# Graph planning prologue spread over more engines: block edge counts on ScalarE, layer-norm statistics inside the one-hot loop, attention weight columns built in the GCN phase, and a small reorder of TensorE work in the GAT loop

A Trainium2 kernel in raw Bass, reviewed for correctness before it was run.

## The reference

~~~python
import numpy as np
import jax
import jax.numpy as jnp
def _softmax(x, axis=-1):
    return jax.nn.softmax(x, axis=axis)
def _gelu(x):
    return jax.nn.gelu(x, approximate=True)
def _silu(x):
    return jax.nn.silu(x)
def _sigmoid(x):
    return jax.nn.sigmoid(x)
def _layernorm(x, axis=-1, eps=1e-05):
    m = jnp.mean(x, axis=axis, keepdims=True)
    v = jnp.var(x, axis=axis, keepdims=True)
    return (x - m) / jnp.sqrt(v + eps)
def _scatter_add(tgt, idx, src, axis=0):
    return tgt.at[idx].add(src)
def _segment_sum(src, seg, n):
    return jax.ops.segment_sum(src, seg, n)
kernel_name = 'mk_gnn_preln_d2_gnn_r32_25fcbc'
def setup_inputs(seed: int=0):
    np.random.seed(seed)
    _w = jnp.asarray
    def _rec_inputs():
        import jax
        import jax.numpy as jnp
        _gk = jax.random.key(seed)
        x = 0.0001963 + 1 * jax.random.normal(jax.random.fold_in(_gk, 1), (3125, 256), jnp.float32)
        _s = jax.random.randint(jax.random.fold_in(_gk, 2), (25000,), 0, 3125, jnp.int32)
        _d = jax.random.randint(jax.random.fold_in(_gk, 3), (25000,), 0, 3125, jnp.int32)
        _loop = jnp.arange(3125, dtype=jnp.int32)
        src = jnp.concatenate([_s, _d, _loop])
        dst = jnp.concatenate([_d, _s, _loop])
        _o = jnp.argsort(dst, stable=True)
        src = src[_o]
        dst = dst[_o]
        return (x, src, dst)
    x, src, dst = _rec_inputs()
    def _L0_gnn_setup():
        import jax, jax.numpy as jnp
        import numpy as np
        N_NODES = 3125
        N_EDGES = 10000
        DIM = 256
        def _graph_conv(src, dst, h, W, b):
            ones = jnp.ones((src.shape[0],), dtype=h.dtype)
            out_deg = jnp.clip(jax.ops.segment_sum(ones, src, num_segments=N_NODES), 1.0)
            in_deg = jnp.clip(jax.ops.segment_sum(ones, dst, num_segments=N_NODES), 1.0)
            h = h * (out_deg ** (-0.5))[:, None]
            agg = jax.ops.segment_sum(h[src], dst, num_segments=N_NODES)
            agg = agg * (in_deg ** (-0.5))[:, None]
            return agg @ W + b
        key = jax.random.key(seed)
        ks = jax.random.split(key, 7)
        src = jax.random.randint(ks[0], (N_EDGES,), 0, N_NODES, dtype=jnp.int32)
        dst = jax.random.randint(ks[1], (N_EDGES,), 0, N_NODES, dtype=jnp.int32)
        node_feature = jax.random.normal(ks[2], (N_NODES, DIM), dtype=jnp.float32)
        s = 1.0 / np.sqrt(DIM)
        W1 = jax.random.normal(ks[3], (DIM, DIM), dtype=jnp.float32) * s
        b1 = jnp.zeros((DIM,), dtype=jnp.float32)
        W2 = jax.random.normal(ks[4], (DIM, DIM), dtype=jnp.float32) * s
        b2 = jnp.zeros((DIM,), dtype=jnp.float32)
        return {'src': src, 'dst': dst, 'node_feature': node_feature, 'W1': W1, 'b1': b1, 'W2': W2, 'b2': b2}
    _L0_gnn_all = _L0_gnn_setup()
    _L0_gnn_in = {k: v for k, v in _L0_gnn_all.items() if k in ('W1', 'b1', 'W2', 'b2')}
    del _L0_gnn_all
    def _L1_gnn_setup():
        import jax, jax.numpy as jnp
        import numpy as np
        N = 50000
        E = 15625
        CH = 256
        H1, C1 = (4, 64)
        H2, C2 = (8, 32)
        CONCAT = H1 * C1 + H2 * C2
        def _layer_norm(x, gamma, beta, eps=1e-05):
            mu = jnp.mean(x, axis=-1, keepdims=True)
            var = jnp.var(x, axis=-1, keepdims=True)
            return (x - mu) * jax.lax.rsqrt(var + eps) * gamma + beta
        def _gat_conv(x, src, dst, W, a_src, a_dst, bias, heads, out_ch, n_nodes):
            h = (x @ W).reshape(n_nodes, heads, out_ch)
            alpha_s = jnp.einsum('nhc,hc->nh', h, a_src)
            alpha_d = jnp.einsum('nhc,hc->nh', h, a_dst)
            e = jax.nn.leaky_relu(alpha_s[src] + alpha_d[dst], negative_slope=0.2)
            m = jax.ops.segment_max(e, dst, num_segments=n_nodes)
            ex = jnp.exp(e - m[dst])
            denom = jax.ops.segment_sum(ex, dst, num_segments=n_nodes)
            a = ex / (denom[dst] + 1e-16)
            msg = h[src] * a[:, :, None]
            out = jax.ops.segment_sum(msg, dst, num_segments=n_nodes)
            return out.reshape(n_nodes, heads * out_ch) + bias
        key = jax.random.key(seed)
        ks = jax.random.split(key, 16)
        s = 0.05
        x = jax.random.normal(ks[0], (N, CH), dtype=jnp.float32)
        edge_index = jax.random.randint(ks[1], (2, E), 0, N, dtype=jnp.int64)
        return {'x': x, 'edge_index': edge_index, 'gamma': jnp.ones((CH,), jnp.float32), 'beta': jnp.zeros((CH,), jnp.float32), 'W1': jax.random.normal(ks[2], (CH, H1 * C1), jnp.float32) * s, 'a_src1': jax.random.normal(ks[3], (H1, C1), jnp.float32) * s, 'a_dst1': jax.random.normal(ks[4], (H1, C1), jnp.float32) * s, 'b1': jnp.zeros((H1 * C1,), jnp.float32), 'W2': jax.random.normal(ks[5], (CH, H2 * C2), jnp.float32) * s, 'a_src2': jax.random.normal(ks[6], (H2, C2), jnp.float32) * s, 'a_dst2': jax.random.normal(ks[7], (H2, C2), jnp.float32) * s, 'b2': jnp.zeros((H2 * C2,), jnp.float32), 'Wu': jax.random.normal(ks[8], (CONCAT, CH), jnp.float32) * s, 'bu': jnp.zeros((CH,), jnp.float32)}
    _L1_gnn_all = _L1_gnn_setup()
    _L1_gnn_in = {k: v for k, v in _L1_gnn_all.items() if k in ('gamma', 'beta', 'W1', 'a_src1', 'a_dst1', 'b1', 'W2', 'a_src2', 'a_dst2', 'b2', 'Wu', 'bu')}
    del _L1_gnn_all
    return {'x': x, 'src': src, 'dst': dst, 'L0_gnn_W1': _L0_gnn_in['W1'], 'L0_gnn_b1': _L0_gnn_in['b1'], 'L0_gnn_W2': _L0_gnn_in['W2'], 'L0_gnn_b2': _L0_gnn_in['b2'], 'L1_gnn_gamma': _L1_gnn_in['gamma'], 'L1_gnn_beta': _L1_gnn_in['beta'], 'L1_gnn_W1': _L1_gnn_in['W1'], 'L1_gnn_a_src1': _L1_gnn_in['a_src1'], 'L1_gnn_a_dst1': _L1_gnn_in['a_dst1'], 'L1_gnn_b1': _L1_gnn_in['b1'], 'L1_gnn_W2': _L1_gnn_in['W2'], 'L1_gnn_a_src2': _L1_gnn_in['a_src2'], 'L1_gnn_a_dst2': _L1_gnn_in['a_dst2'], 'L1_gnn_b2': _L1_gnn_in['b2'], 'L1_gnn_Wu': _L1_gnn_in['Wu'], 'L1_gnn_bu': _L1_gnn_in['bu']}
def reference(x, src, dst, L0_gnn_W1, L0_gnn_b1, L0_gnn_W2, L0_gnn_b2, L1_gnn_gamma, L1_gnn_beta, L1_gnn_W1, L1_gnn_a_src1, L1_gnn_a_dst1, L1_gnn_b1, L1_gnn_W2, L1_gnn_a_src2, L1_gnn_a_dst2, L1_gnn_b2, L1_gnn_Wu, L1_gnn_bu):
    import jax
    import jax.numpy as jnp
    def _L0_gnn_ref(src, dst, node_feature, W1, b1, W2, b2):
        import jax, jax.numpy as jnp
        import numpy as np
        N_NODES = 3125
        N_EDGES = 10000
        DIM = 256
        def _graph_conv(src, dst, h, W, b):
            ones = jnp.ones((src.shape[0],), dtype=h.dtype)
            out_deg = jnp.clip(jax.ops.segment_sum(ones, src, num_segments=N_NODES), 1.0)
            in_deg = jnp.clip(jax.ops.segment_sum(ones, dst, num_segments=N_NODES), 1.0)
            h = h * (out_deg ** (-0.5))[:, None]
            agg = jax.ops.segment_sum(h[src], dst, num_segments=N_NODES)
            agg = agg * (in_deg ** (-0.5))[:, None]
            return agg @ W + b
        h = _graph_conv(src, dst, node_feature, W1, b1)
        h = _graph_conv(src, dst, jax.nn.relu(h), W2, b2)
        return jax.nn.relu(h)
    def _L1_gnn_ref(x, edge_index, gamma, beta, W1, a_src1, a_dst1, b1, W2, a_src2, a_dst2, b2, Wu, bu):
        import jax, jax.numpy as jnp
        import numpy as np
        N = 50000
        E = 15625
        CH = 256
        H1, C1 = (4, 64)
        H2, C2 = (8, 32)
        CONCAT = H1 * C1 + H2 * C2
        def _layer_norm(x, gamma, beta, eps=1e-05):
            mu = jnp.mean(x, axis=-1, keepdims=True)
            var = jnp.var(x, axis=-1, keepdims=True)
            return (x - mu) * jax.lax.rsqrt(var + eps) * gamma + beta
        def _gat_conv(x, src, dst, W, a_src, a_dst, bias, heads, out_ch, n_nodes):
            h = (x @ W).reshape(n_nodes, heads, out_ch)
            alpha_s = jnp.einsum('nhc,hc->nh', h, a_src)
            alpha_d = jnp.einsum('nhc,hc->nh', h, a_dst)
            e = jax.nn.leaky_relu(alpha_s[src] + alpha_d[dst], negative_slope=0.2)
            m = jax.ops.segment_max(e, dst, num_segments=n_nodes)
            ex = jnp.exp(e - m[dst])
            denom = jax.ops.segment_sum(ex, dst, num_segments=n_nodes)
            a = ex / (denom[dst] + 1e-16)
            msg = h[src] * a[:, :, None]
            out = jax.ops.segment_sum(msg, dst, num_segments=n_nodes)
            return out.reshape(n_nodes, heads * out_ch) + bias
        n = x.shape[0]
        loop = jnp.arange(n, dtype=edge_index.dtype)
        src = jnp.concatenate([edge_index[0], loop])
        dst = jnp.concatenate([edge_index[1], loop])
        residual = x
        x_norm = _layer_norm(x, gamma, beta)
        out1 = _gat_conv(x_norm, src, dst, W1, a_src1, a_dst1, b1, H1, C1, n)
        out2 = _gat_conv(x_norm, src, dst, W2, a_src2, a_dst2, b2, H2, C2, n)
        x_cat = jax.nn.elu(jnp.concatenate([out1, out2], axis=-1))
        unified = x_cat @ Wu + bu
        return residual + unified
    edge_index = jnp.stack([src, dst])
    h = jnp.maximum(_layernorm(x, axis=-1), 0.0)
    x = x + _L0_gnn_ref(src, dst, h, L0_gnn_W1, L0_gnn_b1, L0_gnn_W2, L0_gnn_b2)
    h = jnp.maximum(_layernorm(x, axis=-1), 0.0)
    x = x + _L1_gnn_ref(h, edge_index, L1_gnn_gamma, L1_gnn_beta, L1_gnn_W1, L1_gnn_a_src1, L1_gnn_a_dst1, L1_gnn_b1, L1_gnn_W2, L1_gnn_a_src2, L1_gnn_a_dst2, L1_gnn_b2, L1_gnn_Wu, L1_gnn_bu)
    return x
_drawn_inputs = setup_inputs
def setup_inputs(seed=0):
    import zlib
    import numpy as np
    out = dict(_drawn_inputs(seed))
    spreads = {'L0_gnn_b1': (0.0, 0.1),
     'L0_gnn_b2': (0.0, 0.1),
     'L1_gnn_gamma': (1.0, 0.2),
     'L1_gnn_beta': (0.0, 0.1),
     'L1_gnn_b1': (0.0, 0.1),
     'L1_gnn_b2': (0.0, 0.1),
     'L1_gnn_bu': (0.0, 0.1)}
    factors = {'L1_gnn_a_src1': 2.817,
     'L1_gnn_a_dst1': 7.07,
     'L1_gnn_a_src2': 3.093,
     'L1_gnn_a_dst2': 8.0}
    for name, (base, spread) in spreads.items():
        noise = np.random.default_rng([zlib.crc32(name.encode()), seed]).standard_normal(out[name].shape)
        drawn = base * np.exp(spread * noise) if base else spread * noise
        out[name] = jnp.asarray(drawn.astype(out[name].dtype))
    for name, factor in factors.items():
        out[name] = (out[name] * factor).astype(out[name].dtype)
    return out
~~~

## The kernel before

This version passed the check below.

Parts that the change does not touch are left out, as marked.

~~~python
import concourse.bass as bass
from concourse import mybir
from contextlib import ExitStack
F32 = mybir.dt.float32
BF16 = mybir.dt.bfloat16
I32 = mybir.dt.int32
ALU = mybir.AluOpType
ACT = mybir.ActivationFunctionType
AX = mybir.AxisListType
N = 3125
E = 53125
D = 256
BP = 125
BLOCKS = N // BP
P = 128
TILES = 18
HALF = TILES // 2
CAP = P * TILES
UNROLL = 5
SLOTS = 5
AHEAD = 4
PARTS = 9
MAXCH = -(-(BLOCKS + E // CAP) // UNROLL) * UNROLL
NCH = MAXCH + AHEAD
EC = E // BP
H1, C1, H2, C2 = 4, 64, 8, 32
HW = 32
HEADS = 2 * D // HW
ROW3 = 2 * D + HEADS
SIDE = HEADS + D
WC = 2 * D + 2 * HEADS
EPS = 1e-5
BIG = 1e30
ROUND = 1.5 * 2 ** 23
class Chain:
    def __init__(self, eng, sem, base=0):
        self.eng, self.sem, self.base, self.n = eng, sem, base, 0
    def step(self, ins):
        self.n += 1
        ins.then_inc(self.sem, 1)
        self.eng.wait_ge(self.sem, self.base + self.n)
def gnn(nc, x, src, dst, gw1, gb1, gw2, gb2, gamma, beta, aw1, as1, ad1, ab1, aw2, as2, ad2, ab2,
        wu, bu, out):
    ctx = ExitStack()
    with ctx:
        def sb(name, shape, dt=F32):
            return ctx.enter_context(nc.sbuf_tensor(name, shape, dt))
        def sem(name):
            return ctx.enter_context(nc.semaphore(name))
        def dram(name, shape, dt=F32):
            return nc.dram_tensor(name, shape, dt, kind="Internal").ap()
# ... lines 52 to 56 left out
        side_d = dram("side", [N, SIDE])
        ident = sb("ident", [P, P])
        ones = sb("ones", [P, P])
        iota_v = sb("iota_v", [P, BP])
        ring = sb("ring", [P, SLOTS, HALF * ROW3])
        hot = sb("hot", [P, SLOTS, HALF, BP])
        idx = sb("idx", [P, UNROLL, TILES], I32)
        dwin = sb("dwin", [P, UNROLL, TILES + 2], I32)
        cb = sb("cb", [P, UNROLL, 2])
        sout_c = sb("sout_c", [P, UNROLL])
        wg = sb("wg", [P, 2, 2, D])
        bg = sb("bg", [P, 2, D])
        wcat = sb("wcat", [P, 2, WC])
        wu_s = sb("wu_s", [P, 4, D])
        gam = sb("gam", [P, D])
        bet = sb("bet", [P, D])
        bu_s = sb("bu_s", [P, D])
        abT = sb("abT", [P, 4])
        dwf = sb("dwf", [P, TILES + 2])
        pb = [ctx.enter_context(nc.psum_tensor(f"bank{i}", [P, 512], F32)) for i in range(8)]
        s_const = sem("s_const")
        s_ld = sem("s_ld")
        s_x = sem("s_x")
        s_w = sem("s_w")
        s_pad = sem("s_pad")
        s_dve = sem("s_dve")
        s_h1 = sem("s_h1")
        s_hm = sem("s_hm")
        s_cnt = sem("s_cnt")
        s_sc = sem("s_sc")
        s_sq = sem("s_sq")
        s_rt = sem("s_rt")
        s_t1 = sem("s_t1")
        s_plan = sem("s_plan")
        s_pd = sem("s_pd")
        s_go = [sem(f"s_go{i}") for i in range(3)]
        s_st1 = sem("s_st1")
        s_gate = sem("s_gate")
        NOWHERE = 1 << 20
        plan_i = sb("plan_i", [1, 2, NCH], I32)
        niter_i = sb("niter_i", [1, 2], I32)
        class Phase:
            def __init__(self, i):
                self.i = i
                self.rec = [sem(f"rec{i}_{u}") for u in range(UNROLL)]
                self.rows = [sem(f"rows{i}_{s}") for s in range(SLOTS)]
                self.hot = sem(f"hot{i}")
                self.used = sem(f"used{i}")
                self.acc = sem(f"acc{i}")
                self.z = sem(f"z{i}")
                self.t = sem(f"t{i}")
                self.fin = sem(f"fin{i}")
                self.st = sem(f"st{i}")
                self.free = sem(f"free{i}")
                self.dve = sem(f"dve{i}")
# ... lines 112 to 116 left out
        NREC = [4, 4, 5]
        phase_a = ExitStack()
        def sa(name, shape, dt=F32):
            return phase_a.enter_context(nc.sbuf_tensor(name, shape, dt))
        with phase_a:
            src_i = sa("src_i", [BP, EC], I32)
            dst_i = sa("dst_i", [BP, EC], I32)
            src_f = sa("src_f", [BP, EC])
            low_f = sa("low_f", [BP, EC])
            low_b = sa("low_b", [BP, EC], BF16)
            high_b = sa("high_b", [BP, EC], BF16)
            dst_f = sa("dst_f", [BP, EC])
            junk = sa("junk", [BP, EC])
            x_all = ring[0:BP, :, :].rearrange("p s n -> p (s n)")[:, 0:BLOCKS * D].rearrange(
                "p (b d) -> p b d", d=D)
            PC = EC // 25
            iota_r = sa("iota_r", [BP, BP, PC], BF16)
            oh_lo = sa("oh_lo", [BP, 2, BP, PC], BF16)
            oh_hi = sa("oh_hi", [BP, 2, BLOCKS, PC], BF16)
            stats = sa("stats", [BP, BLOCKS, 6])
            mv = sa("mv", [BP, BLOCKS, 2])
            rstd = sa("rstd", [BP, BLOCKS])
            sout = sa("sout", [BP, BLOCKS])
            sc1 = sa("sc1", [BP, BLOCKS])
            nb1 = sa("nb1", [BP, BLOCKS])
            cnt = sa("cnt", [BP, BLOCKS])
            pad_i = sa("pad_i", [1, 2, CAP + 2], I32)
            row = sa("row", [1, 8, BLOCKS + 1])
            grid = sa("grid", [1, NCH * BLOCKS])
            iotas = sa("iotas", [1, NCH * BLOCKS])
            pl = sa("pl", [1, 4, NCH])
            plan_f = sa("plan_f", [1, NCH, 2])
            arow = sa("arow", [P, 2, 2 * D])
            prod = hot[:].rearrange("p s j v -> p (s j v)")[:, 0:4 * D].rearrange("p (s n) -> p s n", s=2)
            with nc.Block() as block:
                @block.sync
                def _(sp):
                    sp.dma_start(src_i[:], src.rearrange("(p c) -> p c", p=BP)).then_inc(s_ld, 16)
                    sp.dma_start(dst_i[:], dst.rearrange("(p c) -> p c", p=BP)).then_inc(s_ld, 16)
                    sp.dma_start(x_all, x.rearrange("(b p) d -> p b d", p=BP)).then_inc(s_x, 16)
                    sp.dma_start(src_lin[0:E].rearrange("(p c) -> p c", p=BP),
                                 src.rearrange("(p c) -> p c", p=BP)).then_inc(s_pad, 16)
                    sp.dma_start(dst_lin[1:1 + E].rearrange("(p c) -> p c", p=BP),
                                 dst.rearrange("(p c) -> p c", p=BP)).then_inc(s_pad, 16)
                    sp.wait_ge(s_const, 1)
                    sp.dma_start(src_lin[E:E + CAP].unsqueeze(0), pad_i[:, 0, 0:CAP]).then_inc(s_pad, 16)
                    sp.dma_start(dst_lin[1 + E:E + CAP + 2].unsqueeze(0),
                                 pad_i[:, 1, 0:CAP + 1]).then_inc(s_pad, 16)
                    sp.dma_start(dst_lin[0:1].unsqueeze(0), pad_i[:, 1, 0:1]).then_inc(s_pad, 16)
                    for w, l in ((gw1, 0), (gw2, 1)):
                        sp.dma_start(wg[:, l], w.rearrange("(c p) n -> p c n", p=P)).then_inc(s_w, 16)
                    sp.dma_start(wcat[:, :, 0:D], aw1.rearrange("(c p) n -> p c n", p=P)).then_inc(s_w, 16)
                    sp.dma_start(wcat[:, :, D:2 * D], aw2.rearrange("(c p) n -> p c n", p=P)).then_inc(s_w, 16)
                    sp.dma_start(wu_s[:], wu.rearrange("(c p) n -> p c n", p=P)).then_inc(s_w, 16)
                    for to, of in ((bg[:, 0], gb1), (bg[:, 1], gb2), (gam[:], gamma), (bet[:], beta),
                                   (bu_s[:], bu),
                                   (arow[:, 0, 0:D], as1.rearrange("h c -> (h c)")),
                                   (arow[:, 0, D:2 * D], as2.rearrange("h c -> (h c)")),
                                   (arow[:, 1, 0:D], ad1.rearrange("h c -> (h c)")),
                                   (arow[:, 1, D:2 * D], ad2.rearrange("h c -> (h c)"))):
                        sp.dma_start(to, of.partition_broadcast(P)).then_inc(s_w, 16)
                    with nc.allow_non_contiguous_dma(reason="biases with features on partitions, once"):
                        sp.dma_start(abT[:, 0:2], ab1.rearrange("(c p) -> p c", p=P)).then_inc(s_w, 16)
                        sp.dma_start(abT[:, 2:4], ab2.rearrange("(c p) -> p c", p=P)).then_inc(s_w, 16)
                    sp.wait_ge(s_plan, 1)
                    sp.dma_start(plan_d.unsqueeze(0), plan_f[:]).then_inc(s_pd, 16)
                    sp.wait_ge(s_sc, 1)
                    with nc.allow_non_contiguous_dma(reason="a scale per node, once"):
                        sp.dma_start(sout_d.rearrange("b p -> p b"), sout[:]).then_inc(s_pd, 16)
                    for b in range(BLOCKS):
                        sp.wait_ge(s_t1, b + 1)
                        sp.dma_start(table[0][b * BP:(b + 1) * BP, :], x_all[:, b, :]).then_inc(s_st1, 16)
                    sp.wait_ge(s_st1, 16 * BLOCKS)
                    sp.wait_ge(s_pd, 32)
                    sp.wait_ge(s_pad, 16 * 5)
                    sp.sem_inc(s_go[0], 1)
                @block.gpsimd
                def _(pool):
                    pool.memset(pad_i[:, 0, :], 0)
                    pool.memset(pad_i[:, 1, :], NOWHERE).then_inc(s_const, 1)
                    pool.iota(iota_r[:], [[1, BP], [0, PC]], base=0, channel_multiplier=0,
                              allow_small_or_imprecise_dtypes=True).then_inc(s_const, 1)
                    pool.iota(iotas[:], [[1, NCH * BLOCKS]], base=0, channel_multiplier=0,
                              allow_small_or_imprecise_dtypes=True)
                    pool.iota(iota_v[:], [[1, BP]], base=0, channel_multiplier=0,
                              allow_small_or_imprecise_dtypes=True)
                    pool.memset(ones[:], 1.0)
                    pool.memset(ident[:], 0.0).then_inc(s_const, 1)
                    pool.wait_ge(s_const, 3)
                    pool.affine_select(ident[:], ident[:], pattern=[[-1, P]], compare_op=ALU.not_equal,
                                       fill=1.0, base=0, channel_multiplier=1).then_inc(s_const, 1)
                @block.vector
                def _(dve):
                    ch = Chain(dve, s_dve)
                    dve.wait_ge(s_ld, 32)
                    ch.step(dve.tensor_copy(src_f[:], src_i[:]))
                    ch.step(dve.tensor_scalar(low_f[:], src_f[:], -float(BP // 2), 1.0 / BP, ALU.add, ALU.mult))
                    ch.step(dve.tensor_scalar(low_f[:], low_f[:], ROUND, None, ALU.add))
                    ch.step(dve.tensor_scalar(low_f[:], low_f[:], -ROUND, None, ALU.add))
                    ch.step(dve.tensor_copy(high_b[:], low_f[:]))
                    ch.step(dve.scalar_tensor_tensor(low_b[:], low_f[:], -float(BP), src_f[:], ALU.mult, ALU.add))
                    dve.wait_ge(s_const, 4)
                    for c in range(25):
                        cs = slice(c * PC, (c + 1) * PC)
                        if c >= 2:
                            dve.wait_ge(s_hm, c - 1)
                        dve.tensor_tensor(oh_lo[:, c % 2], iota_r[:],
                                          low_b[:, cs].unsqueeze(1).to_broadcast([BP, BP, PC]),
                                          ALU.is_equal)
                        dve.tensor_tensor(oh_hi[:, c % 2], iota_r[:, 0:BLOCKS],
                                          high_b[:, cs].unsqueeze(1).to_broadcast([BP, BLOCKS, PC]),
                                          ALU.is_equal).then_inc(s_h1, 1)
                    dve.wait_ge(s_x, 16)
                    for b in range(BLOCKS):
                        last = dve.bn_stats(stats[:, b], x_all[:, b])
                    ch.step(last)
                    for b in range(BLOCKS):
                        last = dve.bn_aggr(mv[:, b], stats[:, b])
                    ch.step(last)
                    dve.tensor_scalar(rstd[:], mv[:, :, 1], EPS, None, ALU.add).then_inc(s_sq, 1)
                    dve.wait_ge(s_hm, 25)
                    dve.tensor_scalar(sout[:], pb[0][0:BP, 0:BLOCKS], 1.0, None, ALU.max).then_inc(s_sq, 1)
                    dve.wait_ge(s_rt, 2)
                    ch.step(dve.reciprocal(rstd[:], rstd[:]))
                    ch.step(dve.reciprocal(sout[:], sout[:]))
                    ch.step(dve.tensor_tensor(sc1[:], rstd[:], sout[:], ALU.mult))
                    dve.scalar_tensor_tensor(nb1[:], mv[:, :, 0], -1.0, sc1[:], ALU.mult,
                                             ALU.mult).then_inc(s_sc, 1)
                    ch.step(dve.tensor_copy(dst_f[:], dst_i[:]))
                    for b in range(1, BLOCKS):
                        ch.step(dve.scalar_tensor_tensor(junk[:], dst_f[:], float(b * BP),
                                                         ones[0:BP, 0:1].to_broadcast([BP, EC]), ALU.is_lt,
                                                         ALU.mult, accum_out=cnt[:, b - 1:b]))
                    dve.sem_inc(s_cnt, 1)
                    dve.wait_ge(s_cnt, 2)
                    st, ln, nch, cum, off = (row[:, i, :] for i in range(5))
                    onerow = row[:, 5, 0:BLOCKS]
                    dve.wait_ge(s_const, 4)
                    dve.memset(onerow, 1.0)
                    dve.memset(st[:, 0:1], 0.0)
                    dve.memset(st[:, BLOCKS:BLOCKS + 1], float(E))
                    ch.step(dve.tensor_copy(st[:, 1:BLOCKS], pb[1][0:1, 0:BLOCKS - 1]))
                    ch.step(dve.tensor_tensor(ln[:, 0:BLOCKS], st[:, 1:BLOCKS + 1], st[:, 0:BLOCKS],
                                              ALU.subtract))
                    M = E // CAP
                    caps = grid[:, 0:M]
                    ch.step(dve.tensor_scalar(caps, iotas[:, 1:1 + M], float(CAP), None, ALU.mult))
                    g2 = grid[:, M:M + BLOCKS * M].rearrange("p (b m) -> p b m", m=M)
                    ch.step(dve.tensor_tensor(g2, ln[:, 0:BLOCKS].unsqueeze(2).to_broadcast([1, BLOCKS, M]),
                                              caps.unsqueeze(1).to_broadcast([1, BLOCKS, M]), ALU.is_gt))
                    ch.step(dve.tensor_reduce(nch[:, 0:BLOCKS], g2, AX.X, ALU.add))
                    ch.step(dve.tensor_scalar(nch[:, 0:BLOCKS], nch[:, 0:BLOCKS], 1.0, None, ALU.add))
                    ch.step(dve.tensor_tensor_scan(cum[:, 0:BLOCKS], onerow, nch[:, 0:BLOCKS], 0.0,
                                                   ALU.mult, ALU.add))
                    gk = grid[:, 0:NCH * (BLOCKS - 1)].rearrange("p (k b) -> p k b", k=NCH)
                    kk = iotas[:, 0:NCH]
                    ch.step(dve.tensor_tensor(gk, kk.unsqueeze(2).to_broadcast([1, NCH, BLOCKS - 1]),
                                              cum[:, 0:BLOCKS - 1].unsqueeze(1).to_broadcast([1, NCH, BLOCKS - 1]),
                                              ALU.is_ge))
                    blk = pl[:, 0, :]
                    ch.step(dve.tensor_reduce(blk, gk, AX.X, ALU.add))
                    ch.step(dve.tensor_tensor(off[:, 0:BLOCKS], nch[:, 0:BLOCKS], cum[:, 0:BLOCKS], ALU.subtract))
                    ch.step(dve.scalar_tensor_tensor(off[:, 0:BLOCKS], off[:, 0:BLOCKS], float(CAP),
                                                     st[:, 0:BLOCKS], ALU.mult, ALU.add))
                    gb = grid[:, 0:NCH * BLOCKS].rearrange("p (k b) -> p k b", k=NCH)
                    ch.step(dve.tensor_tensor(gb, blk.unsqueeze(2).to_broadcast([1, NCH, BLOCKS]),
                                              iotas[:, 0:BLOCKS].unsqueeze(1).to_broadcast([1, NCH, BLOCKS]),
                                              ALU.is_equal))
                    ch.step(dve.tensor_tensor(gb, gb, off[:, 0:BLOCKS].unsqueeze(1).to_broadcast([1, NCH, BLOCKS]),
                                              ALU.mult))
                    base = pl[:, 1, :]
                    ch.step(dve.tensor_reduce(base, gb, AX.X, ALU.add))
                    ch.step(dve.scalar_tensor_tensor(base, kk, float(CAP), base, ALU.mult, ALU.add))
                    ch.step(dve.tensor_scalar(base, base, float(E), None, ALU.min))
                    goes, first = plan_f[:, :, 0], plan_f[:, :, 1]
                    ch.step(dve.memset(goes, 0.0))
                    ch.step(dve.tensor_tensor(goes[:, 1:NCH], blk[:, 1:NCH], blk[:, 0:NCH - 1], ALU.is_equal))
                    ch.step(dve.tensor_scalar(first, blk, float(BP), None, ALU.mult))
                    ch.step(dve.tensor_copy(plan_i[:, 0, :], base))
                    ch.step(dve.tensor_copy(plan_i[:, 1, :], first))
                    T = MAXCH // UNROLL
                    g5 = pl[:, 2, 0:T]
                    ch.step(dve.tensor_scalar(g5, iotas[:, 0:T], float(UNROLL), cum[:, BLOCKS - 1:BLOCKS],
                                              ALU.mult, ALU.is_lt))
                    ch.step(dve.tensor_reduce(pl[:, 3, 0:1], g5, AX.X, ALU.add))
                    ch.step(dve.tensor_scalar(pl[:, 3, 1:2], pl[:, 3, 0:1], -1.0, None, ALU.add))
                    dve.tensor_copy(niter_i[:], pl[:, 3, 0:2]).then_inc(s_plan, 1)
                    dve.wait_ge(s_w, 16 * 16)
                    for c in range(2):
                        for s in range(2):
                            ch.step(dve.tensor_tensor(prod[:, s], wcat[:, c, 0:2 * D], arow[:, s], ALU.mult))
                            lo = 2 * D + s * HEADS
                            for twin in range(2):
                                dve.tensor_reduce(wcat[:, c, lo + twin:lo + 2 * H1:2],
                                                  prod[:, s, 0:D].rearrange("p (h k) -> p h k", k=C1),
                                                  AX.X, ALU.add)
                            ch.step(dve.tensor_reduce(wcat[:, c, lo + 2 * H1:lo + HEADS],
                                                      prod[:, s, D:2 * D].rearrange("p (h k) -> p h k", k=C2),
                                                      AX.X, ALU.add))
                @block.scalar
                def _(act):
                    for n, v in enumerate((rstd, sout)):
                        act.wait_ge(s_sq, n + 1)
                        act.activation(v[:], v[:], ACT.Sqrt).then_inc(s_rt, 1)
                    act.wait_ge(s_sc, 1)
                    for b in range(BLOCKS):
                        act.activation(x_all[:, b], x_all[:, b], ACT.Relu, bias=nb1[:, b:b + 1],
                                       scale=sc1[:, b:b + 1]).then_inc(s_t1, 1)
                @block.tensor
                def _(pe):
                    for c in range(25):
                        pe.wait_ge(s_h1, c + 1)
                        for j in range(PC):
                            last = pe.matmul(pb[0][0:BP, 0:BLOCKS], oh_lo[:, c % 2, :, j], oh_hi[:, c % 2, :, j],
                                             start=(c == 0 and j == 0), stop=(c == 24 and j == PC - 1))
                        last.then_inc(s_hm, 1)
                    pe.wait_ge(s_const, 4)
                    pe.wait_ge(s_cnt, 1)
                    pe.matmul(pb[1][0:1, 0:BLOCKS - 1], ones[0:BP, 0:1], cnt[:, 0:BLOCKS - 1],
                              start=True, stop=True).then_inc(s_cnt, 1)
        def load_record(sp, f, k, u, own):
            base = sp.value_load(plan_i[0:1, 0, bass.ds(k, 1)], min_val=0, max_val=E)
            node = sp.value_load(plan_i[0:1, 1, bass.ds(k, 1)], min_val=0, max_val=N - BP)
            sp.dma_start(idx[:, u], bass.AP(src_lin.tensor, base, [[TILES, P], [1, TILES]])).then_inc(f.rec[u], 16)
            sp.dma_start(dwin[:, u], bass.AP(dst_lin.tensor, base, [[TILES, P], [1, TILES + 2]])).then_inc(f.rec[u], 16)
            sp.dma_start(cb[:, u], bass.AP(plan_d.tensor, k * 2, [[0, P], [1, 2]])).then_inc(f.rec[u], 16)
            own(sp, f, node, u)
        def sp_phase(sp, f, own, store, nst):
            n = sp.value_load(niter_i[0:1, 0:1], min_val=UNROLL, max_val=MAXCH // UNROLL)
            for k in range(AHEAD):
                load_record(sp, f, k, k, own)
            sp.sem_inc(f.free, 1)
            with sp.Fori(0, n) as it:
                for u in range(UNROLL):
# ... lines 351 to 354 left out
                    store(sp, f, node)
                    sp.wait_ge(f.st, (k + 1) * 16 * nst)
                    sp.sem_inc(f.free, 1)
            for u in range(AHEAD):
                sp.wait_ge(f.rec[u], (n + 1) * 16 * NREC[f.i])
            if f.i < 2:
                sp.sem_inc(s_go[f.i + 1], 1)
            else:
                sp.sem_inc(s_gate, 1)
        def pool_phase(pool, f):
            width = D if f.i < 2 else ROW3
            n = pool.value_load(niter_i[0:1, 0:1], min_val=UNROLL, max_val=MAXCH // UNROLL)
            pool.wait_ge(s_go[f.i], 1)
            with pool.Fori(0, n) as it:
                for u in range(UNROLL):
                    pool.wait_ge(f.rec[u], (it + 1) * 16 * NREC[f.i])
                    for g in range(2):
                        q = 2 * u + g
                        pool.wait_ge(f.used, it * (2 * UNROLL) + q + 1)
                        pool.sem_inc(s_gate, 1)
                        for j in range(HALF):
                            t = g * HALF + j
# ... lines 377 to 381 left out
        def make_hot(dve, f, it, u):
            for g in range(2):
                q = 2 * u + g
                dve.wait_ge(f.used, it * (2 * UNROLL) + q + 1)
                dve.tensor_tensor(hot[:, q % SLOTS], iota_v[:].unsqueeze(1).to_broadcast([P, HALF, BP]),
                                  dwf[:, 1 + g * HALF:1 + (g + 1) * HALF].unsqueeze(2).to_broadcast([P, HALF, BP]),
                                  ALU.is_equal).then_inc(f.hot, 1)
        phase_b = ExitStack()
        def sbb(name, shape, dt=F32):
            return phase_b.enter_context(nc.sbuf_tensor(name, shape, dt))
        with phase_b:
            xrow = sbb("xrow", [P, UNROLL, D])
            aggT = sbb("aggT", [P, 2, BP])
            deg = sbb("deg", [P, 1])
            s_in = sbb("s_in", [P, 1])
            part = sbb("part", [P, 2, BP])
            zt = sbb("zt", [P, D])
            row12 = sbb("row12", [P, D])
            x2 = sbb("x2", [P, D])
            h2 = sbb("h2", [P, D])
            xn = sbb("xn", [P, D])
            xnT = sbb("xnT", [P, 2, BP])
            row3 = sbb("row3", [P, ROW3])
            rowS = sbb("rowS", [P, SIDE])
            bst = sbb("bst", [P, 6])
            bmv = sbb("bmv", [P, 2])
            brs = sbb("brs", [P, 2])
            s_h2 = sem("s_h2")
            s_xn = sem("s_xn")
            s_xt = sem("s_xt")
            s_xc = sem("s_xc")
            s_H = sem("s_H")
            s_rs = sem("s_rs")
            LINKS = [5, 19]
            ROOTS = [1, 3]
            def inv_root(dve, ch, f, count, v, ins):
                ins.then_inc(f.sq, 1)
                dve.wait_ge(f.rt, count)
                ch.step(dve.reciprocal(v, v))
            def root(act, f, count, v):
# ... lines 422 to 427 left out
            def gcn_counts(dve, f, it, u):
                dve.wait_ge(f.hot, it * (2 * UNROLL) + 2 * u + 2)
                for g in range(2):
                    last = dve.tensor_reduce(part[:, g], hot[:, (2 * u + g) % SLOTS].rearrange("p j v -> p v j"),
                                             AX.X, ALU.add)
                last.then_inc(f.hc, 1)
            def gcn_vector(dve, f, it, u):
                k = it * UNROLL + u
                ch = Chain(dve, f.dve, 1 + k * LINKS[f.i])
                ahead = (it + (u + 1) // UNROLL, (u + 1) % UNROLL)
                gcn_hot(dve, ch, f, *ahead)
# ... lines 439 to 452 left out
                if f.i == 0:
                    ch.step(dve.scalar_tensor_tensor(zt[0:BP], pb[3][0:BP, 0:D], s_in[0:BP], bg[0:BP, 0],
                                                     ALU.mult, ALU.add))
                    ch.step(dve.tensor_scalar(row12[0:BP], zt[0:BP], 0.0, sout_c[0:BP, u:u + 1],
                                              ALU.max, ALU.mult))
                    dve.sem_inc(f.fin, 1)
                    assert ch.n == LINKS[0], ch.n
                    return
# ... lines 461 to 499 left out
            def gcn_tensor(pe, f, it, u, first=False):
                k = it * UNROLL + u
                for g in range(2):
                    q = 2 * u + g
                    pe.wait_ge(f.hot, it * (2 * UNROLL) + q + 1)
                    rows_wait(pe, f, it, q)
                    for j in range(HALF):
# ... lines 507 to 515 left out
                for g in range(2):
                    last = pe.matmul(pb[2][0:BP, 0:1], part[:, g], ones[:, 0:1], start=(g == 0), stop=(g == 1))
                last.then_inc(f.dg, 1)
                pe.wait_ge(f.acc, k + 1)
# ... lines 520 to 522 left out
            def gcn2_scalar(act, f, it, u):
# ... lines 524 to 535 left out
                act.wait_ge(s_rs, k + 1)
                act.sem_inc(f.fin, 1)
            def own1(sp, f, node, u):
                sp.dma_start(sout_c[0:BP, u:u + 1],
# ... lines 540 to 542 left out
            def store1(sp, f, node):
                sp.dma_start(table[1][bass.ds(node, BP), :], row12[0:BP]).then_inc(f.st, 16)
            def store2(sp, f, node):
                sp.dma_start(table[2][bass.ds(node, BP), :], row3[0:BP]).then_inc(f.st, 16)
                sp.dma_start(side_d[bass.ds(node, BP), :], rowS[0:BP]).then_inc(f.st, 16)
            with nc.Block() as block:
                @block.sync
                def _(sp):
                    sp_phase(sp, ph[0], own1, store1, 1)
                    sp_phase(sp, ph[1], own2, store2, 2)
                @block.gpsimd
                def _(pool):
                    pool_phase(pool, ph[0])
                    pool_phase(pool, ph[1])
                @block.vector
                def _(dve):
                    n = dve.value_load(niter_i[0:1, 0:1], min_val=UNROLL, max_val=MAXCH // UNROLL)
                    dve.memset(aggT[:], 0.0)
                    dve.memset(deg[:], 0.0)
                    dve.wait_ge(s_go[0], 1)
                    for f in ph[0:2]:
                        if f.i == 1:
                            dve.wait_ge(ph[0].hot, n * (2 * UNROLL) + 2)
                            dve.wait_ge(ph[0].hc, n * UNROLL + 1)
                        gcn_hot(dve, Chain(dve, f.dve), f, 0, 0)
                        gcn_counts(dve, f, 0, 0)
                        with dve.Fori(0, n) as it:
                            for u in range(UNROLL):
                                gcn_vector(dve, f, it, u)
                @block.tensor
                def _(pe):
                    n = pe.value_load(niter_i[0:1, 0:1], min_val=UNROLL, max_val=MAXCH // UNROLL)
                    for f in ph[0:2]:
                        pe.sem_inc(f.used, SLOTS)
                        for u in range(UNROLL):
                            gcn_tensor(pe, f, 0, u, first=(u == 0))
# ... lines 579 to 592 left out
        def sc(name, shape, dt=F32):
            return phase_c.enter_context(nc.sbuf_tensor(name, shape, dt))
        with phase_c:
# ... lines 596 to 642 left out
            NUMB = [0, 1, 0, 1, 2]
# ... lines 644 to 709 left out
            def whole_runs(dve, ch, k):
# ... lines 711 to 716 left out
                dve.tensor_tensor(fl[:, :, 0:HEADS].rearrange("p j h -> p h j"), pre[:],
                                  lastf[:].unsqueeze(1).to_broadcast([P, HEADS, TILES]), ALU.mult).then_inc(s_fl, 1)
            def leaky(dve, ch, v):
                ch.step(dve.scalar_tensor_tensor(v, v, 0.2, v, ALU.mult, ALU.max))
# ... lines 721 to 821 left out
            BCB = [6, 4]
# ... lines 823 to 844 left out
            def to_nodes(pe, it, u):
                k = it * UNROLL + u
                pe.wait_ge(f.hot, it * 2 * UNROLL + 2 * u + 2)
                pe.wait_ge(s_fl, k + 1)
                for j in range(TILES):
# ... lines 850 to 852 left out
            def to_edges(pe, k):
# ... lines 854 to 860 left out
                last.then_inc(s_bc, 1)
            def sums(pe, u, g, js):
                q = (2 * u + g) % SLOTS
                for j in js:
                    a, z = (g == 0 and j == 0), (g == 1 and j == HALF - 1)
                    pe.matmul(pb[NUMB[u]][0:BP, :], hot[:, q, j], ring[:, q, j * ROW3:j * ROW3 + 2 * D],
                              start=a, stop=z)
            def denominators(pe, k, u, g):
                if g == 0:
                    pe.wait_ge(s_dc, k + 1)
                for j in range(HALF):
                    last = pe.matmul(pb[3][0:BP, 0:HEADS], hot[:, (2 * u + g) % SLOTS, j], ex[:, u, g * HALF + j],
                                     start=(g == 0 and j == 0), stop=(g == 1 and j == HALF - 1))
                last.then_inc(f.used, 1)
# ... lines 875 to 885 left out
            def gat_tensor(pe, it, u, first=False, last=0):
                k = it * UNROLL + u
                nxt = at(it, u, 1)
                if not first:
                    pe.wait_ge(s_nf, k)
                pe.wait_ge(s_ms, it * 2 * UNROLL + 2 * u + 1)
                sums(pe, u, 0, range(0, 3))
                if last < 2:
                    turn_last(pe, k + 1)
                sums(pe, u, 0, range(3, 9))
                if last < 2:
                    turn_back(pe, k + 1)
                denominators(pe, k, u, 0)
                pe.wait_ge(s_ms, it * 2 * UNROLL + 2 * u + 2)
                sums(pe, u, 1, range(0, 3))
                if last < 2:
                    to_nodes(pe, *nxt)
                if not first:
                    out_turn(pe, k - 1)
                sums(pe, u, 1, range(3, 5))
                if last < 2:
                    to_edges(pe, k + 1)
                if not first:
                    out_project(pe, k - 1)
                sums(pe, u, 1, range(5, 9))
                if last == 0:
                    turn_hot(pe, *at(it, u, 2), 0)
                denominators(pe, k, u, 1)
                if last == 0:
                    turn_hot(pe, *at(it, u, 2), 1)
                    turn_hot(pe, *at(it, u, 2), 2)
            def hot_out(act, k, m):
# ... lines 918 to 920 left out
            def hot_f32(act, it, u):
                for g in range(2):
                    q = 2 * u + g
                    act.wait_ge(s_hb, it * 2 * UNROLL + q + 1)
                    act.copy(hot[:, q % SLOTS], hotb[:, q % SLOTS].rearrange("p v j -> p j v")).then_inc(f.hot, 1)
            def last_out(act, k):
                act.wait_ge(s_tp, k + 1)
# ... lines 928 to 934 left out
            def out_parts(act, k):
                act.wait_ge(s_xt, k + 1)
                for c in range(4):
                    x_c = pb[7][:, c * BP:(c + 1) * BP]
                    last = act.activation(neg[:, c], x_c, ACT.Relu, bias=nabT[:, c:c + 1], scale=-1.0)
                last.then_inc(s_ng, 1)
                for c in range(4):
                    act.activation(pos[:, c], pb[7][:, c * BP:(c + 1) * BP], ACT.Relu, bias=abT[:, c:c + 1])
                act.wait_ge(s_ng, k + 1)
                act.activation(neg[:], neg[:], ACT.Exp, scale=-1.0).then_inc(s_el, 1)
            def gat_scalar(act, it, u, first=False, last=0):
                k = it * UNROLL + u
# ... lines 947 to 969 left out
            def store3(sp, f, node):
                sp.dma_start(out[bass.ds(node, BP), :], res[0:BP]).then_inc(f.st, 16)
            FIRST, LOOP = 200, 175
            with nc.Block() as block:
# ... lines 974 to 977 left out
                def _(pool):
# ... lines 979 to 989 left out
                    pool.affine_select(notp0[:], notp0[:], pattern=[[0, 1]], compare_op=ALU.not_equal,
                                       fill=0.0, base=0, channel_multiplier=1).then_inc(s_c3, 1)
                    pool_phase(pool, f)
                @block.vector
# ... lines 994 to 1056 left out
_INS = ['x', 'src', 'dst', 'L0_gnn_W1', 'L0_gnn_b1', 'L0_gnn_W2', 'L0_gnn_b2', 'L1_gnn_gamma', 'L1_gnn_beta',
        'L1_gnn_W1', 'L1_gnn_a_src1', 'L1_gnn_a_dst1', 'L1_gnn_b1', 'L1_gnn_W2', 'L1_gnn_a_src2',
        'L1_gnn_a_dst2', 'L1_gnn_b2', 'L1_gnn_Wu', 'L1_gnn_bu']
def kernel(**inputs):
# ... lines 1061 to 1066 left out
    for name in _INS:
        a = _np.ascontiguousarray(inputs[name])
        arrays[f"in_{name}_dram"] = a
        args.append(nc.dram_tensor(f"in_{name}_dram", a.shape, _mybir.dt.from_np(a.dtype), kind="ExternalInput").ap())
    args.append(nc.dram_tensor("out_0_dram", (3125, 256), _mybir.dt.float32, kind="ExternalOutput").ap())
# ... lines 1072 to 1075 left out
~~~

## The change

The change shortens VectorE's serial prologue. The counts of edges below each block boundary move to ScalarE as a `Sign` activation with an accumulator, and the plan turns the signed sums back into counts with one add and one multiply. The `bn_stats` of the node rows fill the one-hot loop while TensorE works. The attention columns of `wcat` are computed at the start of the second block, which makes `arow` persistent and gives `prod` its own buffer. In the GAT loop one numerator matmul moves behind the `to_nodes` and `out_turn` work.

~~~diff
--- before.py
+++ after.py
@@ -18,9 +18,8 @@
 CAP = P * TILES
 UNROLL = 5
 SLOTS = 5
 AHEAD = 4
-PARTS = 9
 MAXCH = -(-(BLOCKS + E // CAP) // UNROLL) * UNROLL
 NCH = MAXCH + AHEAD
 EC = E // BP
 H1, C1, H2, C2 = 4, 64, 8, 32
@@ -71,8 +70,9 @@
         gam = sb("gam", [P, D])
         bet = sb("bet", [P, D])
         bu_s = sb("bu_s", [P, D])
         abT = sb("abT", [P, 4])
+        arow = sb("arow", [P, 2, 2 * D])
         dwf = sb("dwf", [P, TILES + 2])
         pb = [ctx.enter_context(nc.psum_tensor(f"bank{i}", [P, 512], F32)) for i in range(8)]
         s_const = sem("s_const")
         s_ld = sem("s_ld")
@@ -82,8 +82,10 @@
         s_dve = sem("s_dve")
         s_h1 = sem("s_h1")
         s_hm = sem("s_hm")
         s_cnt = sem("s_cnt")
+        s_df1 = sem("s_df1")
+        s_ac = sem("s_ac")
         s_sc = sem("s_sc")
         s_sq = sem("s_sq")
         s_rt = sem("s_rt")
         s_t1 = sem("s_t1")
@@ -129,8 +131,9 @@
             junk = sa("junk", [BP, EC])
             x_all = ring[0:BP, :, :].rearrange("p s n -> p (s n)")[:, 0:BLOCKS * D].rearrange(
                 "p (b d) -> p b d", d=D)
             PC = EC // 25
+            XB = 8
             iota_r = sa("iota_r", [BP, BP, PC], BF16)
             oh_lo = sa("oh_lo", [BP, 2, BP, PC], BF16)
             oh_hi = sa("oh_hi", [BP, 2, BLOCKS, PC], BF16)
             stats = sa("stats", [BP, BLOCKS, 6])
@@ -139,16 +142,15 @@
             sout = sa("sout", [BP, BLOCKS])
             sc1 = sa("sc1", [BP, BLOCKS])
             nb1 = sa("nb1", [BP, BLOCKS])
             cnt = sa("cnt", [BP, BLOCKS])
+            lim = sa("lim", [BP, BLOCKS - 1])
             pad_i = sa("pad_i", [1, 2, CAP + 2], I32)
             row = sa("row", [1, 8, BLOCKS + 1])
             grid = sa("grid", [1, NCH * BLOCKS])
             iotas = sa("iotas", [1, NCH * BLOCKS])
             pl = sa("pl", [1, 4, NCH])
             plan_f = sa("plan_f", [1, NCH, 2])
-            arow = sa("arow", [P, 2, 2 * D])
-            prod = hot[:].rearrange("p s j v -> p (s j v)")[:, 0:4 * D].rearrange("p (s n) -> p s n", s=2)
             with nc.Block() as block:
                 @block.sync
                 def _(sp):
                     sp.dma_start(src_i[:], src.rearrange("(p c) -> p c", p=BP)).then_inc(s_ld, 16)
@@ -199,8 +201,10 @@
                     pool.iota(iotas[:], [[1, NCH * BLOCKS]], base=0, channel_multiplier=0,
                               allow_small_or_imprecise_dtypes=True)
                     pool.iota(iota_v[:], [[1, BP]], base=0, channel_multiplier=0,
                               allow_small_or_imprecise_dtypes=True)
+                    pool.iota(lim[:], [[2 * BP, BLOCKS - 1]], base=2 * BP - 1, channel_multiplier=0,
+                              allow_small_or_imprecise_dtypes=True)
                     pool.memset(ones[:], 1.0)
                     pool.memset(ident[:], 0.0).then_inc(s_const, 1)
                     pool.wait_ge(s_const, 3)
                     pool.affine_select(ident[:], ident[:], pattern=[[-1, P]], compare_op=ALU.not_equal,
@@ -208,8 +212,9 @@
                 @block.vector
                 def _(dve):
                     ch = Chain(dve, s_dve)
                     dve.wait_ge(s_ld, 32)
+                    dve.tensor_copy(dst_f[:], dst_i[:]).then_inc(s_df1, 1)
                     ch.step(dve.tensor_copy(src_f[:], src_i[:]))
                     ch.step(dve.tensor_scalar(low_f[:], src_f[:], -float(BP // 2), 1.0 / BP, ALU.add, ALU.mult))
                     ch.step(dve.tensor_scalar(low_f[:], low_f[:], ROUND, None, ALU.add))
                     ch.step(dve.tensor_scalar(low_f[:], low_f[:], -ROUND, None, ALU.add))
@@ -225,11 +230,13 @@
                                           ALU.is_equal)
                         dve.tensor_tensor(oh_hi[:, c % 2], iota_r[:, 0:BLOCKS],
                                           high_b[:, cs].unsqueeze(1).to_broadcast([BP, BLOCKS, PC]),
                                           ALU.is_equal).then_inc(s_h1, 1)
-                    dve.wait_ge(s_x, 16)
-                    for b in range(BLOCKS):
-                        last = dve.bn_stats(stats[:, b], x_all[:, b])
+                        if c == XB:
+                            dve.wait_ge(s_x, 16)
+                        for b in ((c - XB) * 2, (c - XB) * 2 + 1):
+                            if 0 <= b < BLOCKS:
+                                last = dve.bn_stats(stats[:, b], x_all[:, b])
                     ch.step(last)
                     for b in range(BLOCKS):
                         last = dve.bn_aggr(mv[:, b], stats[:, b])
                     ch.step(last)
@@ -241,22 +248,17 @@
                     ch.step(dve.reciprocal(sout[:], sout[:]))
                     ch.step(dve.tensor_tensor(sc1[:], rstd[:], sout[:], ALU.mult))
                     dve.scalar_tensor_tensor(nb1[:], mv[:, :, 0], -1.0, sc1[:], ALU.mult,
                                              ALU.mult).then_inc(s_sc, 1)
-                    ch.step(dve.tensor_copy(dst_f[:], dst_i[:]))
-                    for b in range(1, BLOCKS):
-                        ch.step(dve.scalar_tensor_tensor(junk[:], dst_f[:], float(b * BP),
-                                                         ones[0:BP, 0:1].to_broadcast([BP, EC]), ALU.is_lt,
-                                                         ALU.mult, accum_out=cnt[:, b - 1:b]))
-                    dve.sem_inc(s_cnt, 1)
                     dve.wait_ge(s_cnt, 2)
                     st, ln, nch, cum, off = (row[:, i, :] for i in range(5))
                     onerow = row[:, 5, 0:BLOCKS]
                     dve.wait_ge(s_const, 4)
                     dve.memset(onerow, 1.0)
                     dve.memset(st[:, 0:1], 0.0)
                     dve.memset(st[:, BLOCKS:BLOCKS + 1], float(E))
-                    ch.step(dve.tensor_copy(st[:, 1:BLOCKS], pb[1][0:1, 0:BLOCKS - 1]))
+                    ch.step(dve.tensor_scalar(st[:, 1:BLOCKS], pb[1][0:1, 0:BLOCKS - 1], float(E), 0.5,
+                                              ALU.add, ALU.mult))
                     ch.step(dve.tensor_tensor(ln[:, 0:BLOCKS], st[:, 1:BLOCKS + 1], st[:, 0:BLOCKS],
                                               ALU.subtract))
                     M = E // CAP
                     caps = grid[:, 0:M]
@@ -300,22 +302,17 @@
                                               ALU.mult, ALU.is_lt))
                     ch.step(dve.tensor_reduce(pl[:, 3, 0:1], g5, AX.X, ALU.add))
                     ch.step(dve.tensor_scalar(pl[:, 3, 1:2], pl[:, 3, 0:1], -1.0, None, ALU.add))
                     dve.tensor_copy(niter_i[:], pl[:, 3, 0:2]).then_inc(s_plan, 1)
-                    dve.wait_ge(s_w, 16 * 16)
-                    for c in range(2):
-                        for s in range(2):
-                            ch.step(dve.tensor_tensor(prod[:, s], wcat[:, c, 0:2 * D], arow[:, s], ALU.mult))
-                            lo = 2 * D + s * HEADS
-                            for twin in range(2):
-                                dve.tensor_reduce(wcat[:, c, lo + twin:lo + 2 * H1:2],
-                                                  prod[:, s, 0:D].rearrange("p (h k) -> p h k", k=C1),
-                                                  AX.X, ALU.add)
-                            ch.step(dve.tensor_reduce(wcat[:, c, lo + 2 * H1:lo + HEADS],
-                                                      prod[:, s, D:2 * D].rearrange("p (h k) -> p h k", k=C2),
-                                                      AX.X, ALU.add))
                 @block.scalar
                 def _(act):
+                    act.wait_ge(s_const, 4)
+                    act.wait_ge(s_df1, 1)
+                    for b in range(BLOCKS - 1):
+                        act.activation(junk[:], dst_f[:], ACT.Sign, bias=lim[:, b:b + 1], scale=-2.0,
+                                       accum_out=cnt[:, b:b + 1]).then_inc(s_ac, 1)
+                        act.wait_ge(s_ac, b + 1)
+                    act.sem_inc(s_cnt, 1)
                     for n, v in enumerate((rstd, sout)):
                         act.wait_ge(s_sq, n + 1)
                         act.activation(v[:], v[:], ACT.Sqrt).then_inc(s_rt, 1)
                     act.wait_ge(s_sc, 1)
@@ -402,12 +399,13 @@
             xn = sbb("xn", [P, D])
             xnT = sbb("xnT", [P, 2, BP])
             row3 = sbb("row3", [P, ROW3])
             rowS = sbb("rowS", [P, SIDE])
+            prod = sbb("prod", [P, 2, 2 * D])
             bst = sbb("bst", [P, 6])
             bmv = sbb("bmv", [P, 2])
             brs = sbb("brs", [P, 2])
-            s_h2 = sem("s_h2")
+            s_wa = sem("s_wa")
             s_xn = sem("s_xn")
             s_xt = sem("s_xt")
             s_xc = sem("s_xc")
             s_H = sem("s_H")
@@ -558,8 +556,21 @@
                 def _(dve):
                     n = dve.value_load(niter_i[0:1, 0:1], min_val=UNROLL, max_val=MAXCH // UNROLL)
                     dve.memset(aggT[:], 0.0)
                     dve.memset(deg[:], 0.0)
+                    dve.wait_ge(s_w, 16 * 16)
+                    cw = Chain(dve, s_wa)
+                    for c in range(2):
+                        for s in range(2):
+                            cw.step(dve.tensor_tensor(prod[:, s], wcat[:, c, 0:2 * D], arow[:, s], ALU.mult))
+                            lo = 2 * D + s * HEADS
+                            for twin in range(2):
+                                dve.tensor_reduce(wcat[:, c, lo + twin:lo + 2 * H1:2],
+                                                  prod[:, s, 0:D].rearrange("p (h k) -> p h k", k=C1),
+                                                  AX.X, ALU.add)
+                            cw.step(dve.tensor_reduce(wcat[:, c, lo + 2 * H1:lo + HEADS],
+                                                      prod[:, s, D:2 * D].rearrange("p (h k) -> p h k", k=C2),
+                                                      AX.X, ALU.add))
                     dve.wait_ge(s_go[0], 1)
                     for f in ph[0:2]:
                         if f.i == 1:
                             dve.wait_ge(ph[0].hot, n * (2 * UNROLL) + 2)
@@ -896,14 +907,14 @@
                 if last < 2:
                     turn_back(pe, k + 1)
                 denominators(pe, k, u, 0)
                 pe.wait_ge(s_ms, it * 2 * UNROLL + 2 * u + 2)
-                sums(pe, u, 1, range(0, 3))
+                sums(pe, u, 1, range(0, 2))
                 if last < 2:
                     to_nodes(pe, *nxt)
                 if not first:
                     out_turn(pe, k - 1)
-                sums(pe, u, 1, range(3, 5))
+                sums(pe, u, 1, range(2, 5))
                 if last < 2:
                     to_edges(pe, k + 1)
                 if not first:
                     out_project(pe, k - 1)
~~~

## The check

The check is the build for the chip, then a run in the instruction-level simulator with its race detector on. The run must end, and the outputs must be finite and agree with the reference within bounds. The ways it can end:

A. it passes
B. a data race: two accesses to the same memory (SBUF, PSUM or DRAM) that nothing orders, a PSUM bank conflict among them
C. a semaphore race: a wait that different increments can meet, or an increment or clear that is not ordered with a wait and can change what the wait sees
D. deadlock or hang: instructions wait on each other for ever, whether the build finds the cycle, the simulator stops, or the run times out
E. NaN or inf turns up in an output or on the way
F. wrong values: finite, but they differ from the reference by more than the check allows
G. a read of memory that was never written or still holds another tile's data, or an access out of bounds
H. the build refuses the kernel: no space, an operand or instruction that the hardware rules do not allow, or a check of the builder such as low-precision accumulation
I. the chip stops the program with an error

## The review, before the run

**Counts by sign.**
- `lim[b]` is 250·b + 249, and the activation forms lim − 2·dst, which is odd and so never zero. It is positive exactly when dst < 125·(b+1).
- Summed over 125 partitions this gives 2·count − 53125. `float(E), 0.5, ALU.add, ALU.mult` recovers the count, and every value is an integer below 2^24, so fp32 is exact.
- Columns 0 to 23 of `cnt` are written and the matmul reads `0:BLOCKS - 1`, the same 24. This relies on `accum_out` overwriting `cnt`, which nothing initialises.

**Order of the counts.**
- `dst_f` comes from VectorE with `s_df1`, which ScalarE waits for.
- `lim` is written by GpSimd before the `ident` memset and `affine_select` that raise `s_const` to 3 and 4, and ScalarE waits for 4. `iotas` and `ones` were already guarded this way.
- Each activation raises `s_ac` and is waited for, so reuse of `junk` is ordered.
- ScalarE then raises `s_cnt` to 1, TensorE's matmul raises it to 2, and VectorE waits for 2. No other increment can meet either wait.

**Deadlock in the first block.** ScalarE's counts need only `s_const` and an early VectorE copy. Its `Sqrt` work comes after them, and VectorE waits on `s_rt` before `s_cnt`. TensorE reaches its `s_cnt` wait only after its 25 one-hot chunks. There is no cycle.

**Statistics in the loop.**
- With `XB = 8`, trips 8 to 20 cover blocks 0 to 24, and block 25 is excluded by the bound. `s_x` is awaited at trip 8, before the first read of `x_all`.
- `last` stays the block 24 `bn_stats`. `ch.step(last)` adds its increment after trips 21 to 24 have been emitted, so the update goes onto an older instruction.
- The chain stood at 6, so this increment is the seventh and the wait is for 7. In-order VectorE covers the earlier statistics, as before.

**Attention columns in the second block.**
- `s_w` gets 2+2+1+9+2 = 16 DMAs, and the wait is 16·16.
- `arow` outlives the first block, so a DMA still in flight there does not land in freed memory.
- VectorE waits on `s_w` and finishes the `cw` chain before its first `f.hot` increment. TensorE waits on `f.hot` before any matmul, so its reads of `wg` and `wcat` are ordered after the loads and the column writes.
- `prod` falls at about 16.5–20.6 KB of the phase area, over the old `oh_lo`. TensorE's reads of that ended at `s_hm` 25, which VectorE waited for.
- `junk` and `dst_f` lie under `x2`, `h2` and neighbours. ScalarE's uses end before `s_cnt` reaches 2.

**`niter_i`.** Its copy is now VectorE's last instruction of the first block, with no later chain wait. SP waits on `s_plan` before it can leave the block. The other engines already load `niter_i` on entry with no wait of their own, so they depend on the join between blocks. That join includes SP, so VectorE's load is ordered too.

**Space.**
- Persistent tensors rise from about 138.1 KB to 142.2 KB. The first phase rises only by the 96 bytes of `lim`, to about 201.3 KB. The SBUF page of the Trainium skill gives about 208 KiB usable, 212,992 bytes.
- The second phase, with `prod`, is near 163 KB.
- The third phase gains 4 KB from `arow` and must fit in about 70.8 KB. Its tensors are not shown; the visible uses suggest 50–60 KB.

**GAT reorder.** Matmul j=2 of the second half moves behind `to_nodes` and `out_turn`. It carries no start flag, wait or increment, stays after the `s_ms` wait, and still precedes `denominators`, which releases the slot. Matmuls j=0 and j=1 already left this bank's group open across those calls.

**Removed names.** No visible line uses `PARTS` or `s_h2`.

Least trust: the unseen third phase, for its space and for names it may share or still need. After that, the late increment on `last`.

A 87%, B 3%, C 1%, D 1%, E 1%, F 2%, G 1%, H 4%, I 0%

Forecast: A.

## The result

The version passed the check.

## Which parts matter

Each of these was run through the same check:

- the change without its part at lines 229 to 258 (from `dve.wait_ge(s_x, 16)`) of the kernel before: failed with a data race ("RaceCondition: Single-core race (core 0) / WRITE(cnt) without proper synchronization with prior op READ(cnt) which is PE instruction #426, but this WRITE is only synchronized with PE instructions through #425. / Prior Instruction I-945 :  PE Matmult wait:S[s_cnt]>=1 out=[dt.float32@bank1_set:[[512, 1], [1, 24]]] in=[dt.float32@cnt_set:[[25, 125], [1, 24]], dt.float32@ones_set:[[128, 125], [1, 1]]] start_tensor_calc=True stop_tensor_calc=True tile_size=(128, 32) tile_position=(0, 0)  update:S[s_cnt]++1")

## Why

The run with a part left out bears on `cnt` and `s_cnt`. Leaving out the change at old lines 229 to 258 keeps ScalarE's new counts but restores VectorE's, with `accum_out=cnt[:, b - 1:b]` and `dve.sem_inc(s_cnt, 1)`. It also restores the statistics after the one-hot loop and the plain copy of bank 1 into `st`.

ScalarE's `act.sem_inc(s_cnt, 1)` alone then releases the matmul that reads `cnt`. VectorE writes `cnt` later, after `dve.wait_ge(s_hm, 25)` and `dve.wait_ge(s_rt, 2)`. The second wait puts it behind ScalarE's counts, because the `Sqrt` activations follow them. Nothing puts it behind the count matmul.

The message says this: the write is ordered "only" through PE #425. The one-hot loop issues 25 × 17 = 425 matmuls (`PC = EC // 25`, `EC` = 425), so #426 fits the count matmul, which the tool quotes with `wait:S[s_cnt]>=1`. The message does not name the writing engine. That it is VectorE follows from the code.

In the full change `cnt` has one producer and one reader, in this order:
- Each activation raises `s_ac` and is awaited, so all 24 columns are complete before `act.sem_inc(s_cnt, 1)`.
- TensorE waits for 1, reads, and raises `s_cnt` to 2.
- VectorE waits for 2 and reads bank 1. Nothing writes `cnt` again.

**Encoding.** `lim` is 250·b + 249 and `scale=-2.0`, so the argument of `Sign` is odd and never zero. The sum is 2·count − 53125, which `float(E), 0.5, ALU.add, ALU.mult` turns back into the count. A `lim` base of `2 * BP` would make the argument zero for a `dst` on a boundary and, if `Sign` returns 0 there, a count half an edge too high for each such edge (not run). The decode left out alone was not run either.

**Statistics.** Trips 8 to 20 cover blocks 0 to 24, and `if 0 <= b < BLOCKS` drops block 25. `if c == XB` waits for `s_x` before the first read. `ch.step(last)` waits for the block 24 `bn_stats`, the seventh increment of `s_dve`. With an `XB` above 12 the later blocks would never be computed within 25 trips (not run).

**Attention columns.** `arow` is now allocated outside `phase_a`, so it keeps its address until the second block reads it. VectorE waits for `16 * 16` on `s_w` and finishes the `cw` chain before `gcn_hot`. In the visible code TensorE starts its `gcn_tensor` matmuls after `f.hot`, so `wcat` is complete by then. Allocating `arow` with `sa` and reading it later would leave it in freed memory, where a second phase's tensor could overlap it, depending on its place (not run).

**GAT loop.** Only matmul j=2 of the second half moves. The start flag belongs to the first half's j=0 and the stop flag to the second half's j=8. Order within the group is unchanged, and the slot is released later by `denominators`.

The pass itself closes the questions of space and of the removed names on the paths that ran. It does not show which parts save time, how much room the third phase has left, or whether the statistics, the `wcat` move and the GAT reorder matter separately. No such part was left out alone.

## On a chip

The exact decode of the counts relies on `Sign` returning exactly ±1 in every element. The Trainium skill page on ScalarE's activation LUTs gives sign a 1-ULP generation budget and warns that a function missing from the active table set gives wrong results without a fault, normally prevented by a compiler-placed load; no chip measurement of `Sign` is shown. Nothing shown covers a chip run of this kernel, timing included.

## The review in hindsight

The forecast was right. The deciding step was the trace of `s_cnt`: "ScalarE then raises `s_cnt` to 1, TensorE's matmul raises it to 2, and VectorE waits for 2. No other increment can meet either wait." The sign arithmetic, the bound on the `bn_stats` trips and the move of `arow` were also worked out from the code.

There is one real gap. The section on counts follows `cnt` forward to the matmul's read and stops. It never asks whether anything writes `cnt` after that read, which is the race in the run with a part left out. In the full change the answer is easy to see: the VectorE loop with `accum_out=cnt[:, b - 1:b]` is deleted, and no visible line but ScalarE's activation writes `cnt`. The review treats that deletion as given and does not name it as what the two-step handshake rests on.

Its least trusted places were the space of the third phase and the late increment on `last`. Both held. Distrust of the third phase was fair, since most of its lines are left out.

## What to carry to other kernels

When a reduction moves from one engine to another, confirm that the old producer's writes and its semaphore increment are both gone. In the run with both producers present, one increment released the reader while the other engine still had writes to make. For each handed-over buffer, trace past the read and ask who writes next and what orders that write after the reader.
